# Patch embedding, two linear-attention layers and a mixed-width attention block for two images

A Trainium2 kernel in raw Bass, and a series of changes to it. Each change is traced through the code, then its result is given.

The kernel runs two images through a patch embedding, two linear-attention layers and a final attention block whose weights are mixed by architecture coefficients. A static loop over `STEPS` = 4 interleaves the images, so the layer of one image overlaps the feed-forward tail of the other. Each engine has its own hand-written queue: TensorE fills eight shared PSUM banks, ScalarE does exponentials, Gelu and PSUM copies, VectorE does moments, sums and low parts, and GpSimd does reciprocal roots, biases and weight mixing. Many weights and activations are split into high and low parts, which are multiplied in separate products. Ordering between engines comes from counting semaphores such as `xn_ready`, `turned`, `norm_ready`, `hid_ready` and `x_new`.

## The inputs

The reference program's inputs, by name, type and shape:

~~~text
x: float32 [2, 32, 128, 128]
L0_tok_conv_w: float32 [128, 32, 8, 8]
L0_tok_conv_b: float32 [128]
L0_tok_ln1_g: float32 [2, 128]
L0_tok_ln1_b: float32 [2, 128]
L0_tok_qkv_w: float32 [2, 128, 1536]
L0_tok_out_w: float32 [2, 512, 128]
L0_tok_out_b: float32 [2, 128]
L0_tok_ln2_g: float32 [2, 128]
L0_tok_ln2_b: float32 [2, 128]
L0_tok_ff1_w: float32 [2, 128, 512]
L0_tok_ff1_b: float32 [2, 512]
L0_tok_ff2_w: float32 [2, 512, 128]
L0_tok_ff2_b: float32 [2, 128]
L0_tok_lnf_g: float32 [128]
L0_tok_lnf_b: float32 [128]
L0_tok_head_w: float32 [128, 192]
L0_tok_head_b: float32 [192]
L0_attn_W_qkv: float32 [192, 576]
L0_attn_W_out: float32 [192, 192]
L0_attn_b_out: float32 [192]
L0_ffn_w_fc: float32 [768, 192]
L0_ffn_b_fc: float32 [768]
L0_ffn_w_proj: float32 [192, 768]
L0_ffn_b_proj: float32 [192]
L0_ffn_alpha_e: float32 [3]
L0_ffn_alpha_r: float32 [3]
~~~

## The kernel

This version passes the check below. Parts that the changes do not touch are left out, as marked.

~~~python
from contextlib import ExitStack
import numpy as np
import concourse.bass as bass
from concourse import mybir
F32 = mybir.dt.float32
F32R = mybir.dt.float32r
U8 = mybir.dt.uint8
ALU = mybir.AluOpType
ACT = mybir.ActivationFunctionType
AX_X = mybir.AxisListType.X
P = 128
IMAGES, LAYERS = 2, 2
CHANNELS, SIDE, PATCH = 32, 128, 8
TOKENS = (SIDE // PATCH) ** 2
TILES = TOKENS // P
D = 128
KCONV = CHANNELS * PATCH * PATCH // P
HEADS, DH = 8, 64
INNER = HEADS * DH
PAIRS = INNER // P
FF = 512
FC = FF // P
E = 192
EC = 96
ECH = E // EC
REST = E - P
EP = P + 2 * REST
EPC = EP // P
H3, D3 = 12, 16
HMAX = 768
HC = HMAX // P
EMBED, RATIO = (96, 144, 192), (2, 3, 4)
MIX = len(EMBED) * len(RATIO)
SEG = 48
HSEG, ESEG = HMAX // SEG, E // SEG
EPS_LN, EPS_Z = 1e-5, 1e-6
STEPS = IMAGES * LAYERS
V_ORDER = (0, 2, 1, 3, 4, 6, 5, 7)
COL = {}
# ... lines 40 to 42 left out
NCOL = sum(n for _, n in COL.values())
# ... lines 44 to 47 left out
NROW = _at
CONV_AT = (0, 1, 4, 8, 12, 14, KCONV)
CONV_PIECES = len(CONV_AT) - 1
SECOND_AT = (0, 4, 8, 12, KCONV)
SECOND_PIECES = len(SECOND_AT) - 1
WARM_UP = 5
FC_MIX, PROJ_MIX, BIAS_MIX = 0, EPC * HSEG, EPC * HSEG + HC * (ESEG + 1)
NMIX = BIAS_MIX + ESEG
NALPHA = len(EMBED) + len(RATIO)
ALPHA_AT = P + EC + NCOL
CONV_B_AT = ALPHA_AT + NALPHA
NSMALL = CONV_B_AT + D
def build(nc, small, embed0, patches1, qkv_w, rest_w, rows, mix, fc_w, proj_w, head_w, aqkv_w, aout_w, out):
    with ExitStack() as ctx:
        def sb(name, shape, dt=F32):
            return ctx.enter_context(nc.sbuf_tensor(name, shape, dt))
        def sem(name):
            return ctx.enter_context(nc.semaphore(name))
        def sems(name):
            return [sem(f"{name}{i}") for i in range(IMAGES)]
        def per_image(name, shape):
            return [sb(f"{name}{i}", shape) for i in range(IMAGES)]
        def shared(name, shape):
            return [sb(name, shape)] * IMAGES
# ... lines 72 to 74 left out
        def col(name, n=0, parts=P):
            at = P + EC + COL[name][0] + n
            return small_sb[0:parts, at:at + 1]
# ... lines 78 to 84 left out
        def parts(name, shape):
            return sb(f"{name}_hi", shape, F32R), sb(f"{name}_lo", shape, F32R)
# ... lines 87 to 111 left out
        def outw(l, p):
            return restw[l][:, p * D:(p + 1) * D]
        def ff1w_all(l):
            return restw[l][:, PAIRS * D:PAIRS * D + FF]
        def ff2w(l, c):
            at = PAIRS * D + FF + c * D
            return restw[l][:, at:at + D]
# ... lines 119 to 152 left out
        hid3 = [patches1_sb[:, HC * i:HC * (i + 1), :] for i in range(IMAGES)]
        kv3 = per_image("kv3", [EC, ECH, EC])
        den3 = per_image("den3", [P, TILES, H3])
        z3 = per_image("z3", [P, TILES, H3])
        qzT3 = per_image("qzT3", [EC, ECH, TOKENS])
        cw3 = per_image("cw3", [EC, ECH, E])
        outs = per_image("outs", [P, TILES, E])
        bank = [ctx.enter_context(nc.psum_tensor(f"bank{i}", [P, 512], F32)) for i in range(8)]
        KB, QB, VB = bank[0:2], bank[2:4], bank[4:6]
        SB_, CB = bank[6], bank[7]
        EMB = [KB, [SB_, CB]]
        XB, WB = [VB[0], QB[1]], [VB[1], SB_]
        FF2, FF2_LAST = KB, VB
        HB = [KB[0], SB_]
        T3, T4 = [KB[1], KB[0]], [SB_, CB]
        FB = [[SB_, CB, KB[0]], [KB[0], KB[1], SB_]]
        loaded = {n: sem(f"loaded_{n}") for n in (
            ["small", "mix", "rows", "fc", "proj", "head", "aqkv", "aout", "qkv1"]
            + [f"embed{j}" for j in range(CONV_PIECES)] + [f"second{j}" for j in range(SECOND_PIECES)]
            + [f"qkv0_{n}" for n in "qkv"] + [f"rest{l}" for l in range(LAYERS)])}
        consts_set = sem("consts_set")
        eps_set = sem("eps_set")
        table_loaded = sem("table_loaded")
        mixing = sem("mixing")
        split_hi, split_lo = ({n: sem(f"{n}_{part}") for n in ("qkv0_q", "qkv0_k", "qkv0_v", "qkv1", "ff1_0", "ff1_1", "aqkv", "fc")}
# ... lines 178 to 193 left out
        def step(l, i):
            return IMAGES * l + i
# ... lines 196 to 210 left out
        cw3_done, cw3_ready, qz3_turned, qzT3_ready, out3_done, fc_done, hid3_ready, proj_done = (
            sem(n) for n in ("cw3_done", "cw3_ready", "qz3_turned", "qzT3_ready", "out3_done", "fc_done",
                             "hid3_ready", "proj_done"))
        def LN1(l):
            return 2 * l
        def LN2(l):
            return 2 * l + 1
        LNF, LN3, LN4 = 2 * LAYERS, 2 * LAYERS + 1, 2 * LAYERS + 2
        TURNED = {LNF: 3 * LAYERS + 1, LN3: 3 * LAYERS + 3, LN4: 3 * LAYERS + 5}
        TURNED.update({LN1(l): 3 * l + 2 for l in range(LAYERS)})
        TURNED.update({LN2(l): 3 * l + 3 for l in range(LAYERS)})
        LOW = {LN3: 2 * LAYERS + 1, LN4: 2 * LAYERS + 2}
        LOW.update({n: n + 1 for n in range(2 * LAYERS)})
        XN = {n: TILES * n for n in range(LN4 + 1)}
        HALVES = [SB_, CB]
        def hi3_count(i, n):
            return IMAGES * (n - LN3) + i + 1
        THIRDS = {n: slice(j * INNER, (j + 1) * INNER) for j, n in enumerate("qkv")}
# ... lines 229 to 236 left out
            def second(j):
                at = slice(SECOND_AT[j], SECOND_AT[j + 1])
                sp.dma_start(patches1_sb[:, at, :], patches1[:, at, :]).then_inc(loaded[f"second{j}"], 16)
            def qkv0(n):
                at = slice("qkv".index(n) * INNER, ("qkv".index(n) + 1) * INNER)
                sp.dma_start(qkvw[0][:, at], qkv_w[0][:, at]).then_inc(loaded[f"qkv0_{n}"], 16)
# ... lines 243 to 266 left out
        def _(pe):
            PARTS = {"high": (0, 0), "weight_low": (1, 0), "low": (0, 1)}
            def ends(which, n, chunks):
                return {"start": which == "high" and n == 0, "stop": which == "low" and n == chunks - 1}
# ... lines 271 to 300 left out
            def turn_norm(i, n, dst):
                for t in range(TILES):
                    pe.wait_ge(xn_ready[i], XN[n] + t + 1)
                    mm = nc.tensor.transpose(dst[:, t * P:(t + 1) * P], xn[i][:, t, 0:D], ident)
                mm.then_inc(turned[i], 1)
            def turn_norm3(i, n, banks):
                for c in range(EPC):
                    rows = (P, REST)[c]
                    for t in range(TILES):
                        pe.wait_ge(xn_ready[i], XN[n] + t + 1)
                        mm = nc.tensor.transpose(banks[c][0:rows, t * P:(t + 1) * P], xn[i][:, t, c * P:c * P + rows], ident)
                    mm.then_inc(turned[i], 1)
# ... lines 313 to 321 left out
            def q_part(l, i, t, which):
                return weight_right(QB[t][:], which, lambda part, n: (yT_hi, yT_lo)[part][i][:, t * P:(t + 1) * P],
                                    lambda part, n: qkvw_parts[l][part][:, 0:INNER])
            def v_part(l, i, t, which):
                return weight_right(VB[t][:], which, lambda part, n: (yT_hi, yT_lo)[part][i][:, t * P:(t + 1) * P],
                                    lambda part, n: qkvw_parts[l][part][:, 2 * INNER:3 * INNER])
# ... lines 328 to 372 left out
            def ff1(l, i):
                pe.wait_ge(split_lo[f"ff1_{l}"], 1)
                pe.wait_ge(norm_ready[i], 2 * l + 1)
                ff1_part(l, i, 2, "high")
                ff1_part(l, i, 2, "weight_low")
                pe.wait_ge(norm_ready[i], 2 * l + 2)
                ff1_part(l, i, 0, "high")
                ff1_part(l, i, 0, "weight_low")
                pe.wait_ge(yT_lo_ready[i], LOW[LN2(l)])
                ff1_part(l, i, 0, "low")
                ff1_part(l, i, 1, "high")
                ff1_part(l, i, 1, "weight_low")
                ff1_part(l, i, 1, "low").then_inc(ff1_done[i], 1)
                ff1_part(l, i, 2, "low")
                ff1_part(l, i, 3, "high")
                ff1_part(l, i, 3, "weight_low")
                ff1_part(l, i, 3, "low").then_inc(ff1_done[i], 1)
            def ff2(l, i, banks):
                for c, t in ((0, 0), (0, 1), (1, 1), (1, 0), (2, 0), (3, 0), (2, 1), (3, 1)):
                    pe.wait_ge(hid_ready[i], FC * l + c + 1)
                    mm = nc.tensor.matmul(banks[t][:, 0:D], hid[i][:, c, t * P:(t + 1) * P],
                                          ff2w(l, c), start=(c == 0), stop=(c == FC - 1))
                    if c == FC - 1:
                        mm.then_inc(ff2_done[i], 1)
            def head(i):
                pe.wait_ge(loaded["head"], 16)
                pe.wait_ge(norm_ready[i], 2 * LAYERS + 1)
                for t in range(TILES):
                    mm = nc.tensor.matmul(HB[i][:, t * E:(t + 1) * E], yT[i][:, t * P:(t + 1) * P], headw[:],
                                          start=True, stop=True)
                mm.then_inc(head_done, 1)
            def offset_through_head():
                pe.wait_ge(loaded["head"], 16)
                offset = col("lnf_b").to_broadcast([P, P])
                nc.tensor.matmul(KB[1][:, 0:E], offset, headw[:], start=True, stop=True).then_inc(headb_done, 1)
            def parts3(i, which):
                if which == "high":
# ... lines 410 to 419 left out
            def qk3_part(i, t, which):
                return product3(QB[t][:, 0:2 * E], i, which, slice(t * P, (t + 1) * P), aqkvw_parts, slice(0, 2 * E), False)
            def v3_part(i, t, which):
                return product3(VB[t][:, 0:E], i, which, slice(t * P, (t + 1) * P), aqkvw_parts, slice(2 * E, 3 * E), False)
            def wait_norm3(i, n):
                pe.wait_ge(hi3_ready[0], hi3_count(i, n))
            def wait_norm3_low(i, n):
                pe.wait_ge(yT_lo_ready[i], LOW[n])
            def qk3(i):
                pe.wait_ge(split_lo["aqkv"], EPC)
                pe.wait_ge(end_zeroed, 2)
                wait_norm3(i, LN3)
                qk3_part(i, 0, "high")
                qk3_part(i, 1, "high")
                wait_norm3_low(i, LN3)
                for t in range(TILES):
                    qk3_part(i, t, "low").then_inc(qk3_done, 1)
            def k3_over_tokens(i):
                pe.wait_ge(qk3_ready, TILES * i + TILES)
                for t in range(TILES):
                    mm = nc.tensor.matmul(KB[1][:, 0:E], ones[:, 0:P], ktok[i][:, t, E:2 * E],
                                          start=(t == 0), stop=(t == TILES - 1))
                mm.then_inc(ksum3_done, 1)
            def context3(i):
                pe.wait_ge(v3_ready, TILES * i + TILES)
                for c in range(ECH):
                    for t in range(TILES):
                        mm = nc.tensor.matmul(KB[0][0:EC, c * EC:(c + 1) * EC], v3[i][:, t, c * EC:(c + 1) * EC],
                                              ktok[i][:, t, E + c * EC:E + (c + 1) * EC],
                                              start=(t == 0), stop=(t == TILES - 1))
                mm.then_inc(kv3_done, 1)
            def context_out3(i):
                pe.wait_ge(loaded["aout"], 16)
                pe.wait_ge(kv3_ready, i + 1)
                for c in range(ECH):
                    mm = nc.tensor.matmul(VB[0][0:EC, c * E:(c + 1) * E], kv3[i][:, c, :], aoutw[:, c, :],
                                          start=True, stop=True)
                mm.then_inc(cw3_done, 1)
# ... lines 458 to 472 left out
            def fc3_part(i, hc, which):
                return product3(FB[i][hc // 2][:, (hc % 2) * TOKENS:(hc % 2 + 1) * TOKENS], i, which, slice(0, TOKENS),
                                fcw_parts, slice(hc * P, (hc + 1) * P), True)
            def fc3_chunk(i, hc):
                fc3_part(i, hc, "high")
                return fc3_part(i, hc, "low")
# ... lines 479 to 491 left out
            for s in range(STEPS):
                l, i = divmod(s, IMAGES)
                lp, ip = divmod(s - 1, IMAGES)
                pe.wait_ge(*((split_lo["qkv1"], 3) if l else (split_hi["qkv0_q"], 1)))
                pe.wait_ge(tile0_ready[i], 2 * l + 1)
                q_part(l, i, 0, "high")
# ... lines 498 to 504 left out
                if s == 0:
                    conv(1, 7, 8)
                pe.wait_ge(yT_lo_ready[i], LOW[LN1(l)])
                k_part(l, i, 2, "low")
                k_chunk(l, i, 3).then_inc(k_done[i], 1)
# ... lines 510 to 514 left out
                q_part(l, i, 0, "weight_low")
                q_part(l, i, 0, "low").then_inc(q_done[i], 1)
                q_part(l, i, 1, "weight_low")
                q_part(l, i, 1, "low").then_inc(q_done[i], 1)
                if s == 0:
                    conv(1, 8, 9)
                if l == 0:
                    pe.wait_ge(split_lo["qkv0_v"], 1)
                if s:
                    pe.wait_ge(x_mid[ip], TILES * (lp + 1))
                v_part(l, i, 1, "high")
                v_part(l, i, 0, "high")
                if s:
                    turn_norm(ip, LN2(lp), SB_)
                v_part(l, i, 0, "weight_low")
                v_part(l, i, 0, "low").then_inc(v_done[i], 1)
                v_part(l, i, 1, "weight_low")
                v_part(l, i, 1, "low").then_inc(v_done[i], 1)
                turn_k(l, i)
                if s:
# ... lines 535 to 545 left out
                    pe.wait_ge(x_ready[1], TILES)
                context_out(l, i)
                turn_q(l, i, 1)
                attend(l, i, 0)
                if s < STEPS - 1:
                    turn_norm1(1 - i, (s + 1) // 2, HALVES)
                else:
                    turn_norm(0, LNF, CB)
                attend(l, i, 1)
            offset_through_head()
            head(0)
            turn_norm(1, LN2(1), QB[0])
            ff1(1, 1)
            turn_norm3(0, LN3, T3)
            ff2(1, 1, FF2_LAST)
            qk3(0)
            turn_norm(1, LNF, CB)
            pe.wait_ge(x_new[1], TILES * LAYERS)
            v3_part(0, 0, "high")
            v3_part(0, 0, "low").then_inc(v3_done, 1)
            v3_part(0, 1, "high")
            head(1)
            v3_part(0, 1, "low").then_inc(v3_done, 1)
            k3_over_tokens(0)
            context3(0)
            context_out3(0)
            turn_q3(0)
            turn_norm3(1, LN3, T3)
            attend3(0)
            qk3(1)
            v3_part(1, 0, "high")
            v3_part(1, 0, "low").then_inc(v3_done, 1)
            pe.wait_ge(h2_ready[0], 1)
            v3_part(1, 1, "high")
            turn_norm3(0, LN4, T4)
            v3_part(1, 1, "low").then_inc(v3_done, 1)
            k3_over_tokens(1)
            context3(1)
            pe.wait_ge(split_lo["fc"], EPC)
            wait_norm3(0, LN4)
            wait_norm3_low(0, LN4)
# ... lines 587 to 594 left out
            fc3_chunk(0, 5).then_inc(fc_done, 1)
            pe.wait_ge(mixed_weights, 2)
            for c in range(4):
                proj3(0, c)
# ... lines 599 to 619 left out
        def _(dve):
            def add_moments(i, n, src, t, width, ready, count):
                dve.wait_ge(ready, count)
                if n in (LN1(0), LN3):
                    dve.wait_ge(eps_set, 2 * IMAGES * TILES)
                nc.vector.bn_stats(stats[width][i][:, t, 0:6], src[:, t, 0:width]).then_inc(moments[i], 1)
            def close_moments(i, n, t, width, count):
                dve.wait_ge(moments[i], 2 * TILES * n + count)
                nc.vector.bn_aggr(mv[i][:, t, :], stats[width][i][:, t, :]).then_inc(moments[i], 1)
            def norm_stats(i, n, src, width, ready, count, per_tile):
                for t in range(TILES):
                    add_moments(i, n, src, t, width, ready, count + t * per_tile)
                for t in range(TILES):
                    close_moments(i, n, t, width, t + 1)
            def norm_apply(i, n, src, width):
                dve.wait_ge(rstd_ready[i], n + 1)
                for t in range(TILES):
                    nc.vector.tensor_scalar(xn[i][:, t, 0:width], src[:, t, 0:width], mv[i][:, t, 0:1],
                                            rstd[i][:, t:t + 1], ALU.subtract, ALU.mult).then_inc(xn_ready[i], 1)
            def normf_centre(i):
                for t in range(TILES):
                    dve.wait_ge(moments[i], 2 * TILES * LNF + TILES + t + 1)
                    nc.vector.tensor_scalar(xn[i][:, t, 0:D], x[i][:, t, :], mv[i][:, t, 0:1], None,
                                            ALU.subtract).then_inc(xn_ready[i], 1)
            def head_bias():
                dve.wait_ge(headb_done, 1)
                dve.wait_ge(loaded["rows"], 16)
                nc.vector.tensor_tensor(headb[:], KB[1][:, 0:E], rows_sb[:, ROW["head_b"]:ROW["head_b"] + E],
                                        ALU.add).then_inc(headb_ready, 1)
# ... lines 649 to 658 left out
            def norm2_low(i, l):
                dve.wait_ge(norm_ready[i], 2 * l + 2)
                nc.vector.tensor_tensor(yT_lo[i][:], yT[i][:], yT_hi[i][:].bitcast(F32),
                                        ALU.subtract).then_inc(yT_lo_ready[i], 1)
            def norm3_high(i, n, c, bankof):
                dve.wait_ge(turned[i], TURNED[n] - EPC + c + 1)
                rows = (P, REST)[c]
                nc.vector.tensor_copy((yT3_hi, yT3_end)[c][i][0:rows, :], bankof[0:rows, 0:TOKENS]).then_inc(hi3_ready[c], 1)
            def norm3_low(i, n, c, bankof):
                dve.wait_ge(hi3_ready[c], hi3_count(i, n))
                if c == 0:
                    nc.vector.tensor_tensor(yT3_lo[i][:], bankof[:, 0:TOKENS], yT3_hi[i][:].bitcast(F32), ALU.subtract)
                else:
                    nc.vector.tensor_tensor(yT3_end[i][REST:P, :], bankof[0:REST, 0:TOKENS],
                                            yT3_end[i][0:REST, :].bitcast(F32), ALU.subtract).then_inc(yT_lo_ready[i], 1)
            def weight_low_part(name, n, raw, hi, lo):
                dve.wait_ge(split_hi[name], n)
                nc.vector.tensor_tensor(lo, raw, hi.bitcast(F32), ALU.subtract).then_inc(split_lo[name], 1)
# ... lines 677 to 692 left out
            def mix_sum():
                dve.wait_ge(mixing, 2)
                nc.vector.tensor_reduce(coef[:], weighted[:], AX_X, ALU.add).then_inc(mixing, 1)
# ... lines 696 to 714 left out
            def q_inverse_sum(l, i, t):
                dve.wait_ge(qsum_ready, TILES * step(l, i) + t + 1)
                nc.vector.reciprocal(rqsum[i][:, t, :], qsum[i][:, t, :]).then_inc(rqsum_ready, 1)
# ... lines 718 to 744 left out
            def add_ff(l, i, t, banks):
                if t == 0:
                    dve.wait_ge(xb_ready[i], 2 * l + 2)
                dve.wait_ge(ff2_done[i], TILES * l + t + 1)
                nc.vector.tensor_tensor(x[i][:, t, :], banks[t][:, 0:D], xb[i][:, t, :], ALU.add).then_inc(x_new[i], 1)
            def h_from_head(i, t):
                dve.wait_ge(headb_ready, 1)
                dve.wait_ge(rstd_ready[i], LNF + 1)
                dve.wait_ge(head_done, i + 1)
                nc.vector.scalar_tensor_tensor(out=h[i][:, t, :], in0=HB[i][:, t * E:(t + 1) * E], scalar=rstd[i][:, t:t + 1],
                                               in1=headb[:], op0=ALU.mult, op1=ALU.add).then_inc(h_ready[i], 1)
            def phi3_min(i, t):
                dve.wait_ge(qk3_done, TILES * i + t + 1)
                nc.vector.tensor_scalar(qk3m[i][:, t, :], QB[t][:, 0:2 * E], 0.0, None,
                                        ALU.min).then_inc(qk3m_ready, 1)
            def phi3_sum(i, t):
                dve.wait_ge(qk3e_ready, TILES * i + t + 1)
                nc.vector.scalar_tensor_tensor(out=qk3[i][:, t, :], in0=QB[t][:, 0:2 * E], scalar=0.0,
                                               in1=qk3e[i][:, t, :], op0=ALU.max, op1=ALU.add).then_inc(qk3_ready, 1)
# ... lines 764 to 783 left out
            def qk3_q(i):
                return qk3[i][:, :, 0:E].rearrange("p t (h d) -> p t h d", d=D3)
# ... lines 786 to 790 left out
            def v3_to_sbuf(i, t):
                dve.wait_ge(v3_done, TILES * i + t + 1)
                nc.vector.tensor_copy(v3[i][:, t, :], VB[t][:, 0:E]).then_inc(v3_ready, 1)
            def q3_to_sbuf(i):
                dve.wait_ge(qz3_turned, i + 1)
                nc.vector.tensor_copy(qzT3[i][:].rearrange("p c t -> p (c t)"),
                                      QB[0][0:EC, 0:ECH * TOKENS]).then_inc(qzT3_ready, 1)
# ... lines 798 to 862 left out
                if s == 0:
                    mix_sum()
                add_attention(l, i, 0)
                if s < STEPS - 1:
                    norm1_tile0(1 - i, (s + 1) // 2, SB_)
                    norm1_low(1 - i, (s + 1) // 2)
                add_moments(i, LN2(l), x[i], 0, D, x_mid[i], TILES * l + 1)
                add_attention(l, i, 1)
                close_moments(i, LN2(l), 0, D, 1)
                add_moments(i, LN2(l), x[i], 1, D, x_mid[i], TILES * l + 2)
                close_moments(i, LN2(l), 1, D, 3)
            head_bias()
            norm_apply(1, LN2(1), x[1], D)
            for t in range(TILES):
                h_from_head(0, t)
            norm_stats(0, LN3, h[0], E, h_ready[0], 1, 1)
            norm2_low(1, 1)
            norm_apply(0, LN3, h[0], E)
            for c in range(EPC):
                norm3_high(0, LN3, c, T3[c])
            for c in range(EPC):
                norm3_low(0, LN3, c, T3[c])
            for t in range(TILES):
                add_ff(1, 1, t, FF2_LAST)
            norm_stats(1, LNF, x[1], D, x_new[1], TILES + 1, 1)
            normf_centre(1)
            phi3_min(0, 0)
            phi3_min(0, 1)
            for t in range(TILES):
                phi3_sum(0, t)
            for t in range(TILES):
                h_from_head(1, t)
            norm_stats(1, LN3, h[1], E, h_ready[1], 1, 1)
            q3_times_k_sum(0)
            kv3_masked(0)
            k3_denominator(0)
            k3_guard(0)
            z3_from_denominator(0)
            z3_apply(0)
            norm_apply(1, LN3, h[1], E)
            norm3_high(1, LN3, 0, T3[0])
            for c in range(EPC):
# ... lines 905 to 931 left out
        def _(act):
            def load_table(func):
                nc.scalar.activation(table_in[:], minus_half[:], func).then_inc(table_loaded, 1)
            def norm1_tile1(i, l, bankof):
                g, b = col("ln1_g", l), col("ln1_b", l)
                at = slice(P, 2 * P)
                act.wait_ge(turned[i], TURNED[LN1(l)])
                nc.scalar.activation(yT_hi[i][:, at], bankof[:, at], ACT.Identity, bias=b, scale=g).then_inc(tile1_ready[i], 1)
                nc.scalar.activation(yT[i][:, at], bankof[:, at], ACT.Identity, bias=b, scale=g).then_inc(tile1_ready[i], 1)
            def norm2_high(i, l, bankof):
                act.wait_ge(turned[i], TURNED[LN2(l)])
                nc.scalar.activation(yT_hi[i][:], bankof[:, 0:TOKENS], ACT.Identity, bias=col("ln2_b", l),
                                     scale=col("ln2_g", l)).then_inc(norm_ready[i], 1)
            def norm2_full(i, l, bankof):
                act.wait_ge(turned[i], TURNED[LN2(l)])
                nc.scalar.activation(yT[i][:], bankof[:, 0:TOKENS], ACT.Identity, bias=col("ln2_b", l),
                                     scale=col("ln2_g", l)).then_inc(norm_ready[i], 1)
            def normf(i, bankof):
                act.wait_ge(turned[i], TURNED[LNF])
                nc.scalar.activation(yT[i][:], bankof[:, 0:TOKENS], ACT.Copy, scale=col("lnf_g")).then_inc(norm_ready[i], 1)
            def norm3_high(i, n, c, bankof):
                act.wait_ge(turned[i], TURNED[n] - EPC + c + 1)
                rows = (P, REST)[c]
                nc.scalar.activation((yT3_hi, yT3_end)[c][i][0:rows, :], bankof[0:rows, 0:TOKENS],
                                     ACT.Copy).then_inc(hi3_ready[c], 1)
            def q3_to_sbuf(i):
                act.wait_ge(qz3_turned, i + 1)
                nc.scalar.activation(qzT3[i][:].rearrange("p c t -> p (c t)"),
                                     QB[0][0:EC, 0:ECH * TOKENS], ACT.Copy).then_inc(qzT3_ready, 1)
            def weight_high_part(name, raw, hi):
                nc.scalar.activation(hi, raw, ACT.Copy).then_inc(split_hi[name], 1)
            def k_exp(l, i):
                for c in (2, 3, 0, 1):
                    act.wait_ge(nkmax_ready[i], 2 * l + 2 - c // 2)
                    nc.scalar.activation(kexp[i][:, c, :], KB[c // 2][:, (c % 2) * TOKENS:(c % 2 + 1) * TOKENS],
                                         ACT.Exp, bias=nkmax[i][:, c:c + 1],
                                         accum_out=ksum[i][:, c:c + 1]).then_inc(kexp_ready[i], 1)
            def q_exp(l, i, t):
                act.wait_ge(qsub_ready, TILES * step(l, i) + t + 1)
                nc.scalar.activation(q[i][:, t, :], q[i][:, t, :], ACT.Exp).then_inc(qexp_ready, 1)
            def v_to_sbuf(l, i, t):
                act.wait_ge(v_done[i], TILES * l + t + 1)
                nc.scalar.activation(vtok[i][:, t, :], VB[t][:], ACT.Copy, scale=DH ** -0.5).then_inc(vtok_even_ready[i], 1)
            def context_scaled(l, i, c):
                act.wait_ge(cw_done[i], l + 1)
                act.wait_ge(rksum_ready[i], l + 1)
                if c == 3:
                    act.wait_ge(cw1_ready[i], l + 1)
                nc.scalar.activation(cw[i][:, c, :], WB[c % 2][:, (c // 2) * D:(c // 2 + 1) * D], ACT.Copy,
                                     scale=rksum[i][:, c:c + 1]).then_inc(cw_ready[i], 1)
            def q_to_sbuf(l, i, t):
                act.wait_ge(q_turned[i], TILES * l + t + 1)
                nc.scalar.activation(qT[i][:, t, :], QB[t][:], ACT.Copy).then_inc(qT_ready[i], 1)
            def gelu(l, i):
                for c in range(FC):
                    act.wait_ge(ff1_done[i], 2 * l + c // 2 + 1)
                    src = (SB_ if c < 2 else CB)
                    nc.scalar.activation(hid[i][:, c, :], src[:, (c % 2) * TOKENS:(c % 2 + 1) * TOKENS], ACT.Gelu,
                                         bias=col("ff1_b", l * FC + c)).then_inc(hid_ready[i], 1)
            def phi3_exp(i, t):
                act.wait_ge(qk3m_ready, TILES * i + t + 1)
                nc.scalar.activation(qk3e[i][:, t, :], qk3m[i][:, t, :], ACT.Exp).then_inc(qk3e_ready, 1)
            def v3_to_sbuf(i, t):
                act.wait_ge(v3_done, TILES * i + t + 1)
                nc.scalar.activation(v3[i][:, t, :], VB[t][:, 0:E], ACT.Copy).then_inc(v3_ready, 1)
            def context3_to_sbuf(i):
                act.wait_ge(cw3_done, i + 1)
                nc.scalar.activation(cw3[i][:].rearrange("p c e -> p (c e)"), VB[0][0:EC, 0:ECH * E],
                                     ACT.Copy).then_inc(cw3_ready, 1)
            def gelu3(i):
                act.wait_ge(mixed_weights, 1)
                for hc in range(HC):
                    act.wait_ge(fc_done, HC // 2 * i + hc // 2 + 1)
                    src = FB[i][hc // 2]
                    nc.scalar.activation(hid3[i][:, hc, :], src[:, (hc % 2) * TOKENS:(hc % 2 + 1) * TOKENS],
                                         ACT.Gelu_apprx_tanh, bias=fcb[:, hc:hc + 1]).then_inc(hid3_ready, 1)
            def fc_high_part(c):
                act.wait_ge(fc_mixed, c + 1)
                weight_high_part("fc", fcw[:, c, :], fcw_parts[0][:, c, :])
            act.wait_ge(consts_set, 2)
            load_table(ACT.Exp)
            for n in "qk":
                act.wait_ge(loaded[f"qkv0_{n}"], 16)
                weight_high_part(f"qkv0_{n}", qkvw[0][:, THIRDS[n]], qkvw_parts[0][0][:, THIRDS[n]])
            norm1_tile1(0, 0, VB[1])
            act.wait_ge(loaded["qkv0_v"], 16)
            weight_high_part("qkv0_v", qkvw[0][:, THIRDS["v"]], qkvw_parts[0][0][:, THIRDS["v"]])
            for s in range(STEPS):
                l, i = divmod(s, IMAGES)
                lp, ip = divmod(s - 1, IMAGES)
                k_exp(l, i)
                if s == 0:
                    act.wait_ge(loaded["rest0"], 16)
                    weight_high_part("ff1_0", ff1w_all(0), ff1w_parts[0][0][:])
                if s:
# ... lines 1027 to 1031 left out
                if s == 0:
                    act.wait_ge(loaded["qkv1"], 16)
                    for third in (1, 0, 2):
                        at = slice(third * INNER, (third + 1) * INNER)
                        weight_high_part("qkv1", qkvw[1][:, at], qkvw_parts[1][0][:, at])
                if s:
                    gelu(lp, ip)
                    if s < STEPS - 1:
                        load_table(ACT.Exp)
                q_to_sbuf(l, i, 0)
                for c in (0, 2, 3):
                    context_scaled(l, i, c)
                q_to_sbuf(l, i, 1)
                if s < STEPS - 1:
                    norm1_tile1(1 - i, (s + 1) // 2, CB)
                if s == 1:
                    act.wait_ge(loaded["rest1"], 16)
                    weight_high_part("ff1_1", ff1w_all(1), ff1w_parts[1][0][:])
                    fc_high_part(0)
                if s == 2:
                    act.wait_ge(loaded["aqkv"], 16)
                    weight_high_part("aqkv", aqkvw, aqkvw_parts[0][:])
                if s == STEPS - 1:
                    normf(0, CB)
                    fc_high_part(1)
            norm2_high(1, 1, QB[0])
            norm2_full(1, 1, QB[0])
            gelu(1, 1)
            load_table(ACT.Exp)
            phi3_exp(0, 0)
            normf(1, CB)
            phi3_exp(0, 1)
            for t in range(TILES):
                v3_to_sbuf(0, t)
            context3_to_sbuf(0)
            q3_to_sbuf(0)
            norm3_high(1, LN3, 1, T3[1])
            phi3_exp(1, 0)
            v3_to_sbuf(1, 0)
            phi3_exp(1, 1)
            for c in range(EPC):
                norm3_high(0, LN4, c, T4[c])
            load_table(ACT.Gelu_apprx_tanh)
            context3_to_sbuf(1)
            gelu3(0)
            norm3_high(1, LN4, 1, T4[1])
            gelu3(1)
        @block.gpsimd
        def _(pool):
            def rsqrt(i, n):
                pool.wait_ge(moments[i], 2 * TILES * (n + 1))
                nc.gpsimd.tensor_tensor(rstd[i][:], mv[i][:, :, 1], minus_half[:], ALU.pow).then_inc(rstd_ready[i], 1)
            def after_norm(i, n):
                pool.wait_ge(xn_ready[i], XN[n] + TILES)
            def norm2_low(i, l):
                pool.wait_ge(norm_ready[i], 2 * l + 2)
                nc.gpsimd.tensor_tensor(yT_lo[i][:], yT[i][:], yT_hi[i][:].bitcast(F32),
                                        ALU.subtract).then_inc(yT_lo_ready[i], 1)
            def add_bias(i, name, l, ready, count):
                pool.wait_ge(loaded["rows"], 16)
                pool.wait_ge(ready, count)
                at = ROW[name] + l * D
                nc.gpsimd.tensor_tensor(xb[i][:], x[i][:], rows_sb[:, at:at + D].unsqueeze(1).to_broadcast([P, TILES, D]),
                                        ALU.add).then_inc(xb_ready[i], 1)
            def normalise_q(l, i, t):
                pool.wait_ge(rqsum_ready, TILES * step(l, i) + t + 1)
                nc.gpsimd.tensor_tensor(qn[i][:, t, :].rearrange("p (h d) -> p h d", h=HEADS),
                                        q[i][:, t, :].rearrange("p (h d) -> p h d", h=HEADS),
                                        rqsum[i][:, t, :].unsqueeze(2).to_broadcast([P, HEADS, DH]),
                                        ALU.mult).then_inc(qn_ready[i], 1)
            def add_bias3(i, row, ready, count):
                pool.wait_ge(ready, count)
                nc.gpsimd.tensor_tensor(hb[i][:], h[i][:], row.unsqueeze(1).to_broadcast([P, TILES, E]),
                                        ALU.add).then_inc(hb_ready[i], 1)
            def mix_biases():
                pool.wait_ge(mixing, 3)
                pool.wait_ge(loaded["rows"], 16)
                b_fc = small_sb[:, P + EC + COL["b_fc"][0]:P + EC + COL["b_fc"][0] + HC]
                nc.gpsimd.tensor_tensor(fcb[:], proj_mix[:, :, ESEG], b_fc, ALU.mult)
                b_proj = rows_sb[:, ROW["b_proj"]:ROW["b_proj"] + E].rearrange("p (s n) -> p s n", n=SEG)
                nc.gpsimd.tensor_tensor(projb[:].rearrange("p (s n) -> p s n", n=SEG), b_proj,
                                        bias_mix.unsqueeze(2).to_broadcast([P, ESEG, SEG]),
                                        ALU.mult).then_inc(mixed_weights, 1)
            def mix_fc(c):
                pool.wait_ge(mixing, 3)
                pool.wait_ge(loaded["fc"], 16)
                view = fcw[:, c, :].rearrange("p (s n) -> p s n", n=SEG)
                nc.gpsimd.tensor_tensor(view, view, fc_mix[:, c, :].unsqueeze(2).to_broadcast([P, HSEG, SEG]),
                                        ALU.mult).then_inc(fc_mixed, 1)
            def mix_proj(first, last):
                pool.wait_ge(loaded["proj"], 16)
                for c in range(first, last):
                    view = projw[:, c, :].rearrange("p (s n) -> p s n", n=SEG)
                    part = nc.gpsimd.tensor_tensor(view, view,
                                                   proj_mix[:, c, 0:ESEG].unsqueeze(2).to_broadcast([P, ESEG, SEG]),
                                                   ALU.mult)
                    if c == HC - 1:
                        part.then_inc(mixed_weights, 1)
            def weight_low_part(name, n, raw, hi, lo):
                pool.wait_ge(split_hi[name], n)
                nc.gpsimd.tensor_tensor(lo, raw, hi.bitcast(F32), ALU.subtract).then_inc(split_lo[name], 1)
            def third(w, n):
                at = (1, 0, 2)[n] * INNER
                return w[:, at:at + INNER]
            def qkv1_low_part(n):
                weight_low_part("qkv1", n + 1, third(qkvw[1], n), third(qkvw_parts[1][0], n), third(qkvw_parts[1][1], n))
            def aqkv_low_part(c):
                rows = slice(0, (P, REST)[c])
                weight_low_part("aqkv", 1, aqkvw[rows, c, :], aqkvw_parts[0][rows, c, :], aqkvw_parts[1][rows, c, :])
            def fc_low_part(c):
                rows = slice(0, (P, REST)[c])
                weight_low_part("fc", c + 1, fcw[rows, c, :], fcw_parts[0][rows, c, :], fcw_parts[1][rows, c, :])
            b_out = rows_sb[:, ROW["b_out"]:ROW["b_out"] + E]
            pool.wait_ge(loaded["small"], 16)
            pool.wait_ge(consts_set, 2)
            rsqrt(0, LN1(0))
            after_norm(0, LN1(0))
            for n in "qv":
                weight_low_part(f"qkv0_{n}", 1, qkvw[0][:, THIRDS[n]], qkvw_parts[0][0][:, THIRDS[n]],
                                qkvw_parts[0][1][:, THIRDS[n]])
            for s in range(STEPS):
                l, i = divmod(s, IMAGES)
                lp, ip = divmod(s - 1, IMAGES)
                if l == 0:
                    add_bias(i, "out_b", 0, x_ready[i], TILES)
                else:
                    add_bias(i, "out_b", l, x_new[i], TILES * l)
                if s == 0:
                    weight_low_part("ff1_0", 1, ff1w_all(0), ff1w_parts[0][0][:], ff1w_parts[0][1][:])
                else:
                    if s == 1:
                        pool.wait_ge(yT_lo_ready[1], LOW[LN1(0)])
                        qkv1_low_part(0)
                    if s == 2:
                        mix_fc(0)
                    if s == 3:
                        fc_low_part(0)
                    rsqrt(ip, LN2(lp))
                    after_norm(ip, LN2(lp))
                    if s == 1:
                        qkv1_low_part(1)
                    if s == 2:
                        weight_low_part("ff1_1", 1, ff1w_all(1), ff1w_parts[1][0][:], ff1w_parts[1][1][:])
                    if s == 3:
                        aqkv_low_part(0)
                    norm2_low(ip, lp)
                    add_bias(ip, "ff2_b", lp, x_mid[ip], TILES * (lp + 1))
                    if s == 1:
                        qkv1_low_part(2)
                    if s == 2:
                        mix_fc(1)
                    if s == 3:
                        aqkv_low_part(1)
                for t in range(TILES):
                    normalise_q(l, i, t)
                rsqrt(1 - i, LN1((s + 1) // 2))
                if s < STEPS - 1:
                    after_norm(1 - i, LN1((s + 1) // 2))
            rsqrt(1, LN2(1))
            rsqrt(0, LN3)
            after_norm(0, LN3)
            add_bias(1, "ff2_b", 1, x_mid[1], TILES * LAYERS)
            fc_low_part(1)
            rsqrt(1, LNF)
            add_bias3(0, b_out, h_ready[0], TILES)
            mix_proj(0, 2)
            rsqrt(1, LN3)
            after_norm(1, LN3)
            mix_proj(2, 4)
            add_bias3(1, b_out, h_ready[1], TILES)
            rsqrt(0, LN4)
            after_norm(0, LN4)
            mix_biases()
            mix_proj(4, HC)
            pool.wait_ge(mixed_weights, 2)
            add_bias3(0, projb[:], h2_ready[0], 1)
            rsqrt(1, LN4)
            after_norm(1, LN4)
            add_bias3(1, projb[:], h2_ready[1], 1)
def _chunks(w, rows):
    return np.ascontiguousarray(w.reshape(w.shape[0] // rows, rows, w.shape[1]).transpose(1, 0, 2))
def _ends_twice(w):
    return np.concatenate([w, w[P:]])
def kernel(**inputs):
    import concourse.bacc as bacc
    from concourse.bass_utils import run_bass_kernel_spmd
    a = {k: np.asarray(v) for k, v in inputs.items()}
    T = "L0_tok_"
    g = SIDE // PATCH
    xt = a["x"].reshape(IMAGES, CHANNELS, g, PATCH, g, PATCH).transpose(0, 1, 3, 5, 2, 4)
    xt = xt.reshape(IMAGES, KCONV * P, TOKENS)
# ... lines 1223 to 1259 left out
    args = {k: nc.dram_tensor(f"in_{k}", v.shape, U8 if v.dtype == np.uint8 else F32, kind="ExternalInput").ap()
            for k, v in host.items()}
    out = nc.dram_tensor("out_tokens", (IMAGES, P, TILES, E), F32, kind="ExternalOutput").ap()
# ... lines 1263 to 1267 left out
~~~

## The check

Each version is built for the chip and then run in the instruction-level simulator with its race detector on. The run must end, and the outputs must be finite and agree with the reference within bounds. A version can fail by a data race (a PSUM bank conflict among them), a semaphore race, a deadlock, NaN or inf, wrong values, a read of memory that it has not written, or a refusal by the build. The simulator fills memory that was never written with NaN and refuses most reads of bytes that still belong to an earlier tile.

## Change 1, to the kernel above

~~~diff
--- before.py
+++ after.py
@@ -162,7 +162,7 @@
         SB_, CB = bank[6], bank[7]
         EMB = [KB, [SB_, CB]]
         XB, WB = [VB[0], QB[1]], [VB[1], SB_]
-        FF2, FF2_LAST = KB, VB
+        FF2, FF2_LAST = KB, [SB_, CB]
         HB = [KB[0], SB_]
         T3, T4 = [KB[1], KB[0]], [SB_, CB]
         FB = [[SB_, CB, KB[0]], [KB[0], KB[1], SB_]]
@@ -394,6 +394,14 @@
                                           ff2w(l, c), start=(c == 0), stop=(c == FC - 1))
                     if c == FC - 1:
                         mm.then_inc(ff2_done[i], 1)
+            def ff2_last(l, i):
+                for t in range(TILES):
+                    pe.wait_ge(hid_ready[i], FC * l + FC // 2 * (t + 1))
+                    for c in range(FC):
+                        pe.wait_ge(hid_ready[i], FC * l + c + 1)
+                        mm = nc.tensor.matmul(FF2_LAST[t][:, 0:D], hid[i][:, c, t * P:(t + 1) * P],
+                                              ff2w(l, c), start=(c == 0), stop=(c == FC - 1))
+                    mm.then_inc(ff2_done[i], 1)
             def head(i):
                 pe.wait_ge(loaded["head"], 16)
                 pe.wait_ge(norm_ready[i], 2 * LAYERS + 1)
@@ -555,17 +563,16 @@
             offset_through_head()
             head(0)
             turn_norm(1, LN2(1), QB[0])
+            turn_norm3(0, LN3, T3)
             ff1(1, 1)
-            turn_norm3(0, LN3, T3)
-            ff2(1, 1, FF2_LAST)
             qk3(0)
-            turn_norm(1, LNF, CB)
-            pe.wait_ge(x_new[1], TILES * LAYERS)
             v3_part(0, 0, "high")
             v3_part(0, 0, "low").then_inc(v3_done, 1)
             v3_part(0, 1, "high")
+            v3_part(0, 1, "low").then_inc(v3_done, 1)
+            ff2_last(1, 1)
+            turn_norm(1, LNF, CB)
             head(1)
-            v3_part(0, 1, "low").then_inc(v3_done, 1)
             k3_over_tokens(0)
             context3(0)
             context_out3(0)
@@ -872,24 +879,24 @@
                 add_moments(i, LN2(l), x[i], 1, D, x_mid[i], TILES * l + 2)
                 close_moments(i, LN2(l), 1, D, 3)
             head_bias()
-            norm_apply(1, LN2(1), x[1], D)
             for t in range(TILES):
                 h_from_head(0, t)
             norm_stats(0, LN3, h[0], E, h_ready[0], 1, 1)
-            norm2_low(1, 1)
+            norm_apply(1, LN2(1), x[1], D)
             norm_apply(0, LN3, h[0], E)
             for c in range(EPC):
                 norm3_high(0, LN3, c, T3[c])
             for c in range(EPC):
                 norm3_low(0, LN3, c, T3[c])
+            norm2_low(1, 1)
+            phi3_min(0, 0)
+            phi3_min(0, 1)
+            for t in range(TILES):
+                phi3_sum(0, t)
             for t in range(TILES):
                 add_ff(1, 1, t, FF2_LAST)
             norm_stats(1, LNF, x[1], D, x_new[1], TILES + 1, 1)
             normf_centre(1)
-            phi3_min(0, 0)
-            phi3_min(0, 1)
-            for t in range(TILES):
-                phi3_sum(0, t)
             for t in range(TILES):
                 h_from_head(1, t)
             norm_stats(1, LN3, h[1], E, h_ready[1], 1, 1)
@@ -1005,9 +1012,6 @@
                     src = FB[i][hc // 2]
                     nc.scalar.activation(hid3[i][:, hc, :], src[:, (hc % 2) * TOKENS:(hc % 2 + 1) * TOKENS],
                                          ACT.Gelu_apprx_tanh, bias=fcb[:, hc:hc + 1]).then_inc(hid3_ready, 1)
-            def fc_high_part(c):
-                act.wait_ge(fc_mixed, c + 1)
-                weight_high_part("fc", fcw[:, c, :], fcw_parts[0][:, c, :])
             act.wait_ge(consts_set, 2)
             load_table(ACT.Exp)
             for n in "qk":
@@ -1047,22 +1051,23 @@
                 if s == 1:
                     act.wait_ge(loaded["rest1"], 16)
                     weight_high_part("ff1_1", ff1w_all(1), ff1w_parts[1][0][:])
-                    fc_high_part(0)
                 if s == 2:
                     act.wait_ge(loaded["aqkv"], 16)
                     weight_high_part("aqkv", aqkvw, aqkvw_parts[0][:])
                 if s == STEPS - 1:
                     normf(0, CB)
-                    fc_high_part(1)
+                if s >= 2:
+                    act.wait_ge(fc_mixed, s - 1)
+                    weight_high_part("fc", fcw[:, s - 2, :], fcw_parts[0][:, s - 2, :])
             norm2_high(1, 1, QB[0])
             norm2_full(1, 1, QB[0])
             gelu(1, 1)
             load_table(ACT.Exp)
             phi3_exp(0, 0)
-            normf(1, CB)
             phi3_exp(0, 1)
             for t in range(TILES):
                 v3_to_sbuf(0, t)
+            normf(1, CB)
             context3_to_sbuf(0)
             q3_to_sbuf(0)
             norm3_high(1, LN3, 1, T3[1])
~~~

The change puts the last feed-forward product into SB_ and CB through a new ff2_last, and reorders the matching Tensor, Vector and Scalar work, with the first fc high part one step later. Two things are to be checked: whether gelu(1, 1) has read SB_ and CB before ff2_last overwrites them, and whether norm2_low(1, 1), now behind norm3_low(0, LN3), can complete for the ff1 that waits on it.

`gelu(l, i)` reads `SB_` in chunks 0 and 1 and `CB` in chunks 2 and 3, adding one to `hid_ready[i]` per chunk. `gelu(0, 1)` leaves `hid_ready[1]` at 4, so `gelu(1, 1)` takes it from 4 to 8. In `ff2_last(1, 1)` tile 0 waits for 4 + 2 = 6 before its first product into `SB_`. Tile 1 waits for 4 + 4 = 8 before its first product into `CB`. Each bank has had both its Gelu reads by then.

`ff1(1, 1)` waits for `yT_lo_ready[1]` at `LOW[LN2(1)]` = 4, which `norm2_low(1, 1)` supplies. Ahead of that call on VectorE, `norm3_high(0, LN3, c, T3[c])` waits for `turned[0]` at 8 and 9. Those counts come from `turn_norm3(0, LN3, T3)`, now before `ff1(1, 1)` on TensorE and fed by `norm_apply(0, LN3, h[0], E)`, earlier on VectorE. The own wait of `norm2_low`, `norm_ready[1]` at 4, is met by `norm2_full(1, 1, QB[0])` after `turn_norm(1, LN2(1), QB[0])`, also before `ff1`. No link returns to `ff1`.

Verdict: it passes the check.

Result: the version passed the check.

## Change 2, on top of change 1

~~~diff
--- before.py
+++ after.py
@@ -1104,8 +1104,8 @@
                                         q[i][:, t, :].rearrange("p (h d) -> p h d", h=HEADS),
                                         rqsum[i][:, t, :].unsqueeze(2).to_broadcast([P, HEADS, DH]),
                                         ALU.mult).then_inc(qn_ready[i], 1)
-            def add_bias3(i, row, ready, count):
-                pool.wait_ge(ready, count)
+            def add_bias3(i, row, ready):
+                pool.wait_ge(ready, 1)
                 nc.gpsimd.tensor_tensor(hb[i][:], h[i][:], row.unsqueeze(1).to_broadcast([P, TILES, E]),
                                         ALU.add).then_inc(hb_ready[i], 1)
             def mix_biases():
@@ -1165,12 +1165,7 @@
                     weight_low_part("ff1_0", 1, ff1w_all(0), ff1w_parts[0][0][:], ff1w_parts[0][1][:])
                 else:
                     if s == 1:
-                        pool.wait_ge(yT_lo_ready[1], LOW[LN1(0)])
                         qkv1_low_part(0)
-                    if s == 2:
-                        mix_fc(0)
-                    if s == 3:
-                        fc_low_part(0)
                     rsqrt(ip, LN2(lp))
                     after_norm(ip, LN2(lp))
                     if s == 1:
@@ -1183,36 +1178,35 @@
                     add_bias(ip, "ff2_b", lp, x_mid[ip], TILES * (lp + 1))
                     if s == 1:
                         qkv1_low_part(2)
-                    if s == 2:
-                        mix_fc(1)
-                    if s == 3:
-                        aqkv_low_part(1)
+                    else:
+                        mix_fc(s - 2)
+                        mix_proj(s - 2, s - 1)
                 for t in range(TILES):
                     normalise_q(l, i, t)
                 rsqrt(1 - i, LN1((s + 1) // 2))
-                if s < STEPS - 1:
-                    after_norm(1 - i, LN1((s + 1) // 2))
+                after_norm(1 - i, LN1((s + 1) // 2))
+            aqkv_low_part(1)
             rsqrt(1, LN2(1))
+            after_norm(1, LN2(1))
+            add_bias(1, "ff2_b", 1, x_mid[1], TILES * LAYERS)
             rsqrt(0, LN3)
             after_norm(0, LN3)
-            add_bias(1, "ff2_b", 1, x_mid[1], TILES * LAYERS)
+            fc_low_part(0)
             fc_low_part(1)
             rsqrt(1, LNF)
-            add_bias3(0, b_out, h_ready[0], TILES)
-            mix_proj(0, 2)
+            after_norm(1, LNF)
+            add_bias3(0, b_out, h_ready[0])
+            mix_biases()
+            mix_proj(2, HC)
             rsqrt(1, LN3)
             after_norm(1, LN3)
-            mix_proj(2, 4)
-            add_bias3(1, b_out, h_ready[1], TILES)
+            add_bias3(1, b_out, h_ready[1])
             rsqrt(0, LN4)
             after_norm(0, LN4)
-            mix_biases()
-            mix_proj(4, HC)
-            pool.wait_ge(mixed_weights, 2)
-            add_bias3(0, projb[:], h2_ready[0], 1)
+            add_bias3(0, projb[:], h2_ready[0])
             rsqrt(1, LN4)
             after_norm(1, LN4)
-            add_bias3(1, projb[:], h2_ready[1], 1)
+            add_bias3(1, projb[:], h2_ready[1])
 def _chunks(w, rows):
     return np.ascontiguousarray(w.reshape(w.shape[0] // rows, rows, w.shape[1]).transpose(1, 0, 2))
 def _ends_twice(w):
~~~

The change reorders the GpSimd queue, spreading mix_fc and mix_proj over the steps, adding after_norm waits, dropping two other waits and giving add_bias3 a fixed count of 1. Two things are to be checked: whether both tiles of h[i] are written before add_bias3 reads them, and whether projb is complete before add_bias3(0, projb[:], h2_ready[0]) reads it without the wait on mixed_weights.

`h_from_head` adds one to `h_ready[i]` per tile, and `add_bias3(0, b_out, h_ready[0])` reads both tiles, so its own count of 1 names only the first. Earlier on GpSimd, `rsqrt(0, LN3)` waits for `moments[0]` at 2 * 2 * 6 = 24. That total includes both `bn_stats` of `norm_stats(0, LN3, h[0], E, h_ready[0], 1, 1)`, and the one for tile 1 waits for `h_ready[0]` at 2. For image 1, `rsqrt(1, LN3)` stands before `add_bias3(1, b_out, h_ready[1])` with the same counts. Both tiles are written first.

`mix_biases()` writes `projb` and now stands before `rsqrt(1, LN3)`, which takes `rstd_ready[1]` to 6. VectorE's `norm_apply(1, LN3, h[1], E)` waits for 6 and takes `xn_ready[1]` to 12, the count `after_norm(1, LN3)` awaits. By the Trainium skill's "GPSIMD Engine Reference", an instruction completes when all eight cores are done, and a core finishes its share of one before starting the next. The completed `rsqrt` therefore covers the `projb` write, and `add_bias3(0, projb[:], h2_ready[0])` follows that wait.

Verdict: it passes the check.

Result: the version passed the check.

## Change 3, on top of change 1

~~~diff
--- before.py
+++ after.py
@@ -563,16 +563,17 @@
             offset_through_head()
             head(0)
             turn_norm(1, LN2(1), QB[0])
+            ff1(1, 1)
             turn_norm3(0, LN3, T3)
-            ff1(1, 1)
+            ff2(1, 1, FF2_LAST)
             qk3(0)
+            turn_norm(1, LNF, CB)
+            pe.wait_ge(x_new[1], TILES * LAYERS)
             v3_part(0, 0, "high")
             v3_part(0, 0, "low").then_inc(v3_done, 1)
             v3_part(0, 1, "high")
+            head(1)
             v3_part(0, 1, "low").then_inc(v3_done, 1)
-            ff2_last(1, 1)
-            turn_norm(1, LNF, CB)
-            head(1)
             k3_over_tokens(0)
             context3(0)
             context_out3(0)
@@ -879,6 +880,7 @@
                 add_moments(i, LN2(l), x[i], 1, D, x_mid[i], TILES * l + 2)
                 close_moments(i, LN2(l), 1, D, 3)
             head_bias()
+            norm_apply(1, LN2(1), x[1], D)
             for t in range(TILES):
                 h_from_head(0, t)
             norm_stats(0, LN3, h[0], E, h_ready[0], 1, 1)
~~~

The change calls ff2 with FF2_LAST at SB_ and CB instead of ff2_last, puts ff1(1, 1) before turn_norm3(0, LN3, T3), and adds a norm_apply(1, LN2(1)) call after head_bias. Two things are to be checked: whether gelu has read CB before ff2 first writes it, and whether norm2_low(1, 1) can signal yT_lo_ready[1] to ff1 before PE reaches turn_norm3.

`ff2` waits for `hid_ready[1]` at 5 before its first two products, and the second, `(0, 1)`, writes `FF2_LAST[1]`, which is `CB`. `gelu(1, 1)` reads `CB` in the chunks counted 7 and 8, so those reads are unordered against the write.

`norm2_low(1, 1)` still follows `norm3_high` on VectorE, which waits for `turned[0]` at 8 from `turn_norm3(0, LN3, T3)`. TensorE now holds that behind `ff1(1, 1)`, which waits for `yT_lo_ready[1]` at 4 from `norm2_low`. This circle closes before `ff2` is reached.

`norm_apply(1, LN2(1), x[1], D)` now runs twice on VectorE, both times before `norm3_high`, so its fault is met first. The first call takes `xn_ready[1]` to 7 and 8, and `turn_norm(1, LN2(1), QB[0])` reads tile 0 of `xn[1]` at 7. The second call rewrites that tile after waiting only for `rstd_ready[1]` at 4, long met. VectorE's last wait on TensorE, `head_done` at 1, covers `head(0)`, just before `turn_norm`. The write to `xn[1]` races with the transpose; it repeats equal values, but the circle would hang a chip.

Verdict: it fails with a data race.

Result: the version failed with a data race.

~~~text
RaceCondition: Single-core race (core 0)
WRITE(xn1) without proper synchronization with prior op READ(xn1) which is PE instruction #437, but this WRITE is only synchronized with PE instructions through #436.
Prior Instruction I-678 :  PE Matmult wait:S[xn_ready1]>=7 out=[dt.float32@bank2_set:[[512, 128], [1, 128]]] in=[dt.float32@small_sb_set:[[382, 128], [1, 128]], dt.float32@xn1_set:[[384, 128], [1, 128]]] start_tensor_calc=True stop_tensor_calc=True is_transpose=True tile_size=(128, 128) tile_position=(0, 0) 
[cut]
~~~

## Change 4, on top of change 2

~~~diff
--- before.py
+++ after.py
@@ -162,7 +162,7 @@
         SB_, CB = bank[6], bank[7]
         EMB = [KB, [SB_, CB]]
         XB, WB = [VB[0], QB[1]], [VB[1], SB_]
-        FF2, FF2_LAST = KB, [SB_, CB]
+        FF2, FF2_LAST = KB, VB
         HB = [KB[0], SB_]
         T3, T4 = [KB[1], KB[0]], [SB_, CB]
         FB = [[SB_, CB, KB[0]], [KB[0], KB[1], SB_]]
@@ -394,14 +394,6 @@
                                           ff2w(l, c), start=(c == 0), stop=(c == FC - 1))
                     if c == FC - 1:
                         mm.then_inc(ff2_done[i], 1)
-            def ff2_last(l, i):
-                for t in range(TILES):
-                    pe.wait_ge(hid_ready[i], FC * l + FC // 2 * (t + 1))
-                    for c in range(FC):
-                        pe.wait_ge(hid_ready[i], FC * l + c + 1)
-                        mm = nc.tensor.matmul(FF2_LAST[t][:, 0:D], hid[i][:, c, t * P:(t + 1) * P],
-                                              ff2w(l, c), start=(c == 0), stop=(c == FC - 1))
-                    mm.then_inc(ff2_done[i], 1)
             def head(i):
                 pe.wait_ge(loaded["head"], 16)
                 pe.wait_ge(norm_ready[i], 2 * LAYERS + 1)
@@ -563,16 +555,17 @@
             offset_through_head()
             head(0)
             turn_norm(1, LN2(1), QB[0])
+            ff1(1, 1)
             turn_norm3(0, LN3, T3)
-            ff1(1, 1)
+            ff2(1, 1, FF2_LAST)
             qk3(0)
+            turn_norm(1, LNF, CB)
+            pe.wait_ge(x_new[1], TILES * LAYERS)
             v3_part(0, 0, "high")
             v3_part(0, 0, "low").then_inc(v3_done, 1)
             v3_part(0, 1, "high")
+            head(1)
             v3_part(0, 1, "low").then_inc(v3_done, 1)
-            ff2_last(1, 1)
-            turn_norm(1, LNF, CB)
-            head(1)
             k3_over_tokens(0)
             context3(0)
             context_out3(0)
@@ -879,24 +872,24 @@
                 add_moments(i, LN2(l), x[i], 1, D, x_mid[i], TILES * l + 2)
                 close_moments(i, LN2(l), 1, D, 3)
             head_bias()
+            norm_apply(1, LN2(1), x[1], D)
             for t in range(TILES):
                 h_from_head(0, t)
             norm_stats(0, LN3, h[0], E, h_ready[0], 1, 1)
-            norm_apply(1, LN2(1), x[1], D)
+            norm2_low(1, 1)
             norm_apply(0, LN3, h[0], E)
             for c in range(EPC):
                 norm3_high(0, LN3, c, T3[c])
             for c in range(EPC):
                 norm3_low(0, LN3, c, T3[c])
-            norm2_low(1, 1)
+            for t in range(TILES):
+                add_ff(1, 1, t, FF2_LAST)
+            norm_stats(1, LNF, x[1], D, x_new[1], TILES + 1, 1)
+            normf_centre(1)
             phi3_min(0, 0)
             phi3_min(0, 1)
             for t in range(TILES):
                 phi3_sum(0, t)
-            for t in range(TILES):
-                add_ff(1, 1, t, FF2_LAST)
-            norm_stats(1, LNF, x[1], D, x_new[1], TILES + 1, 1)
-            normf_centre(1)
             for t in range(TILES):
                 h_from_head(1, t)
             norm_stats(1, LN3, h[1], E, h_ready[1], 1, 1)
@@ -1064,10 +1057,10 @@
             gelu(1, 1)
             load_table(ACT.Exp)
             phi3_exp(0, 0)
+            normf(1, CB)
             phi3_exp(0, 1)
             for t in range(TILES):
                 v3_to_sbuf(0, t)
-            normf(1, CB)
             context3_to_sbuf(0)
             q3_to_sbuf(0)
             norm3_high(1, LN3, 1, T3[1])
@@ -1104,8 +1097,8 @@
                                         q[i][:, t, :].rearrange("p (h d) -> p h d", h=HEADS),
                                         rqsum[i][:, t, :].unsqueeze(2).to_broadcast([P, HEADS, DH]),
                                         ALU.mult).then_inc(qn_ready[i], 1)
-            def add_bias3(i, row, ready):
-                pool.wait_ge(ready, 1)
+            def add_bias3(i, row, ready, count):
+                pool.wait_ge(ready, count)
                 nc.gpsimd.tensor_tensor(hb[i][:], h[i][:], row.unsqueeze(1).to_broadcast([P, TILES, E]),
                                         ALU.add).then_inc(hb_ready[i], 1)
             def mix_biases():
@@ -1194,19 +1187,18 @@
             fc_low_part(0)
             fc_low_part(1)
             rsqrt(1, LNF)
-            after_norm(1, LNF)
-            add_bias3(0, b_out, h_ready[0])
+            add_bias3(0, b_out, h_ready[0], TILES)
             mix_biases()
             mix_proj(2, HC)
             rsqrt(1, LN3)
             after_norm(1, LN3)
-            add_bias3(1, b_out, h_ready[1])
+            add_bias3(1, b_out, h_ready[1], TILES)
             rsqrt(0, LN4)
             after_norm(0, LN4)
-            add_bias3(0, projb[:], h2_ready[0])
+            add_bias3(0, projb[:], h2_ready[0], 1)
             rsqrt(1, LN4)
             after_norm(1, LN4)
-            add_bias3(1, projb[:], h2_ready[1])
+            add_bias3(1, projb[:], h2_ready[1], 1)
 def _chunks(w, rows):
     return np.ascontiguousarray(w.reshape(w.shape[0] // rows, rows, w.shape[1]).transpose(1, 0, 2))
 def _ends_twice(w):
~~~

The change returns the last feed-forward product to VB with the earlier engine order, restores the count argument of add_bias3, and removes after_norm(1, LNF) from the GpSimd queue. Two things are to be checked: whether projb is ordered before add_bias3 reads it with no wait on mixed_weights, and whether the wait on x_new[1] covers every add_ff read of VB before v3_part writes there.

`mix_biases()` writes `projb` between `add_bias3(0, b_out, h_ready[0], TILES)` and `mix_proj(2, HC)`; the removed `after_norm(1, LNF)` stood before it and gave no order between that write and its reader. Next come `rsqrt(1, LN3)`, raising `rstd_ready[1]` to 6, and `after_norm(1, LN3)`, waiting for `xn_ready[1]` at 12. Only `norm_apply(1, LN3, h[1], E)` on VectorE brings the counts 11 and 12, and it waits for that 6.

The Trainium skill's "GPSIMD Engine Reference" states that each core finishes its share of one instruction before the next, and that completion takes all eight cores. When `rsqrt(1, LN3)` has signalled, `projb` is whole. `add_bias3(0, projb[:], h2_ready[0], 1)` is issued behind that wait, so its read is ordered.

`add_ff(1, 1, t, FF2_LAST)` is the reader of `VB[t]` and adds one to `x_new[1]` per tile, on top of the 2 from layer 0. `pe.wait_ge(x_new[1], TILES * LAYERS)` asks for 4, so both reads are complete. `v3_part(0, 0, "high")` and `v3_part(0, 1, "high")` stand behind it on TensorE, and each bank is free when written.

Verdict: it passes the check.

Result: the version passed the check.
